# Re-ordering of the first group's start-up work into the main loop, with matching changes to attention buffering and to the output-bias precompute split

A Trainium2 kernel in Tile, reviewed for correctness before it was run.

## The reference

~~~python
import numpy as np
import jax
import jax.numpy as jnp
def _softmax(x, axis=-1):
    return jax.nn.softmax(x, axis=axis)
def _gelu(x):
    return jax.nn.gelu(x, approximate=True)
def _silu(x):
    return jax.nn.silu(x)
def _sigmoid(x):
    return jax.nn.sigmoid(x)
def _layernorm(x, axis=-1, eps=1e-5):
    m = jnp.mean(x, axis=axis, keepdims=True)
    v = jnp.var(x, axis=axis, keepdims=True)
    return (x - m) / jnp.sqrt(v + eps)
def _scatter_add(tgt, idx, src, axis=0):
    return tgt.at[idx].add(src)
def _segment_sum(src, seg, n):
    return jax.ops.segment_sum(src, seg, n)
kernel_name = 'mk_adj_preln_d2_adj_256_6af9d3'
def setup_inputs(seed: int = 0):
    np.random.seed(seed)
    _w = jnp.asarray
    def _rec_inputs():
        import jax
        import jax.numpy as jnp
        _gk = jax.random.key(seed)
        x = -0.0002928 + 1 * jax.random.normal(jax.random.fold_in(_gk, 1), (128, 128, 256), jnp.float32)
        _a = jax.random.bernoulli(jax.random.fold_in(_gk, 2), 0.03125, (128, 128, 128))
        _a = jnp.logical_or(_a, jnp.swapaxes(_a, -1, -2))
        _a = jnp.logical_or(_a, jnp.eye(128, dtype=bool))
        _af = _a.astype(jnp.float32)
        _af = _af * jax.random.uniform(jax.random.fold_in(_gk, 3), (128, 128, 128), jnp.float32, 0.05, 1)
        adj = _af
        return x, adj
    x, adj = _rec_inputs()
    def _L0_gnn_setup():
        import jax, jax.numpy as jnp
        import numpy as np
        key = jax.random.key(seed)
        k1, k2, k3, k4 = jax.random.split(key, 4)
        B, N, F_in, F_out = (8, 2048, 256, 256)
        x = jax.random.normal(k1, (B, N, F_in), dtype=jnp.float32)
        adj = jax.random.uniform(k2, (B, N, N), dtype=jnp.float32)
        stdv = 1.0 / np.sqrt(F_out)
        weight = jax.random.uniform(k3, (F_in, F_out), dtype=jnp.float32, minval=-stdv, maxval=stdv)
        bias = jax.random.uniform(k4, (F_out,), dtype=jnp.float32, minval=-stdv, maxval=stdv)
        return {'x': x, 'adj': adj, 'weight': weight, 'bias': bias}
    _L0_gnn_all = _L0_gnn_setup()
    _L0_gnn_in = {k: v for k, v in _L0_gnn_all.items() if k in ('weight', 'bias', )}
    del _L0_gnn_all
    def _L1_gnn_setup():
        import jax, jax.numpy as jnp
        import numpy as np
        DIM = 256
        HEADS = 8
        BS = 8
        N = 1024
        NEG = -1000000000.0
        key = jax.random.key(seed)
        ks = jax.random.split(key, 8)
        feats = jax.random.normal(ks[0], (BS, N, DIM), dtype=jnp.float32)
        adj_mat = (jax.random.uniform(ks[1], (BS, N, N)) < 0.1).astype(jnp.float32)
        s = 1.0 / np.sqrt(DIM)
        fc_w = jax.random.normal(ks[2], (DIM, DIM * HEADS), dtype=jnp.float32) * s
        fc_b = jnp.zeros((DIM * HEADS,), dtype=jnp.float32)
        q_w = jax.random.normal(ks[3], (DIM, 1), dtype=jnp.float32) * s
        q_b = jnp.zeros((1,), dtype=jnp.float32)
        k_w = jax.random.normal(ks[4], (DIM, 1), dtype=jnp.float32) * s
        k_b = jnp.zeros((1,), dtype=jnp.float32)
        fp_w = jax.random.normal(ks[5], (DIM * HEADS, DIM), dtype=jnp.float32) * (1.0 / np.sqrt(DIM * HEADS))
        fp_b = jnp.zeros((DIM,), dtype=jnp.float32)
        return {'feats': feats, 'adj_mat': adj_mat, 'fc_w': fc_w, 'fc_b': fc_b, 'q_w': q_w, 'q_b': q_b, 'k_w': k_w, 'k_b': k_b, 'fp_w': fp_w, 'fp_b': fp_b}
    _L1_gnn_all = _L1_gnn_setup()
    _L1_gnn_in = {k: v for k, v in _L1_gnn_all.items() if k in ('fc_w', 'fc_b', 'q_w', 'q_b', 'k_w', 'k_b', 'fp_w', 'fp_b', )}
    del _L1_gnn_all
    return {
        "x": x,
        "adj": adj,
        "L0_gnn_weight": _L0_gnn_in["weight"],
        "L0_gnn_bias": _L0_gnn_in["bias"],
        "L1_gnn_fc_w": _L1_gnn_in["fc_w"],
        "L1_gnn_fc_b": _L1_gnn_in["fc_b"],
        "L1_gnn_q_w": _L1_gnn_in["q_w"],
        "L1_gnn_q_b": _L1_gnn_in["q_b"],
        "L1_gnn_k_w": _L1_gnn_in["k_w"],
        "L1_gnn_k_b": _L1_gnn_in["k_b"],
        "L1_gnn_fp_w": _L1_gnn_in["fp_w"],
        "L1_gnn_fp_b": _L1_gnn_in["fp_b"],
    }
def reference(x, adj, L0_gnn_weight, L0_gnn_bias, L1_gnn_fc_w, L1_gnn_fc_b, L1_gnn_q_w, L1_gnn_q_b, L1_gnn_k_w, L1_gnn_k_b, L1_gnn_fp_w, L1_gnn_fp_b):
    import jax
    import jax.numpy as jnp
    def _L0_gnn_ref(x, adj, weight, bias):
        import jax, jax.numpy as jnp
        import numpy as np
        support = jnp.einsum('bni,io->bno', x, weight)
        out = jnp.einsum('bnm,bmo->bno', adj, support)
        return out + bias
    def _L1_gnn_ref(feats, adj_mat, fc_w, fc_b, q_w, q_b, k_w, k_b, fp_w, fp_b):
        import jax, jax.numpy as jnp
        import numpy as np
        DIM = 256
        HEADS = 8
        BS = 8
        N = 1024
        NEG = -1000000000.0
        bs, n, dim = feats.shape
        feat_proj = (feats @ fc_w + fc_b).reshape(bs, n, HEADS, dim).transpose(0, 2, 1, 3)
        q = feat_proj @ q_w + q_b
        k = feat_proj @ k_w + k_b
        logits = q + jnp.swapaxes(k, -1, -2)
        masked = logits + (1.0 - adj_mat[:, None]) * NEG
        masked = jax.nn.leaky_relu(masked, negative_slope=0.01)
        attn = jax.nn.softmax(masked, axis=-1)
        out = attn @ feat_proj
        out = out.transpose(0, 2, 1, 3).reshape(bs, n, HEADS * dim)
        out = out @ fp_w + fp_b + feats
        return jax.nn.sigmoid(out)
    h = jnp.maximum(_layernorm(x, axis=-1), 0.0)
    x = x + _L0_gnn_ref(h, adj, L0_gnn_weight, L0_gnn_bias)
    h = jnp.maximum(_layernorm(x, axis=-1), 0.0)
    x = x + _L1_gnn_ref(h, adj, L1_gnn_fc_w, L1_gnn_fc_b, L1_gnn_q_w, L1_gnn_q_b, L1_gnn_k_w, L1_gnn_k_b, L1_gnn_fp_w, L1_gnn_fp_b)
    return x
_drawn_inputs = setup_inputs
def setup_inputs(seed=0):
    import zlib
    import numpy as np
    out = dict(_drawn_inputs(seed))
    spreads = {'L1_gnn_fc_b': (0.0, 0.661), 'L1_gnn_fp_b': (0.0, 0.646)}
    factors = {'L0_gnn_bias': 2.747}
    for name, (base, spread) in spreads.items():
        noise = np.random.default_rng([zlib.crc32(name.encode()), seed]).standard_normal(out[name].shape)
        drawn = base * np.exp(spread * noise) if base else spread * noise
        out[name] = jnp.asarray(drawn.astype(out[name].dtype))
    for name, factor in factors.items():
        out[name] = (out[name] * factor).astype(out[name].dtype)
    return out
~~~

## The kernel before

This version passed the check below.

~~~python
from contextlib import ExitStack
import concourse.bass as bass
import concourse.tile as tile
from concourse import mybir
from concourse.bass import ts
from concourse.masks import make_identity
from concourse._compat import with_exitstack
FP = mybir.dt.float32
AF = mybir.ActivationFunctionType
ALU = mybir.AluOpType
AX = mybir.AxisListType
PSUM = bass.MemoryType.PSUM
P = 128
D = 256
NC = D // P
H = 8
HD = H * D
GB = 4
Q = 32
NB = P // Q
NEG = -1000000000.0
EPS = 1e-5
@with_exitstack
def gnn_then_gat_kernel(
    ctx: ExitStack,
    tc: tile.TileContext,
    x: bass.AP,
    adj: bass.AP,
    w0: bass.AP,
    b0: bass.AP,
    fc_w: bass.AP,
    fc_b: bass.AP,
    q_w: bass.AP,
    q_b: bass.AP,
    k_w: bass.AP,
    k_b: bass.AP,
    fp_w: bass.AP,
    fp_b: bass.AP,
    out: bass.AP,
):
    nc = tc.nc
    NG = x.shape[0] // GB
    const = ctx.enter_context(tc.tile_pool(name="const", bufs=1))
    io = ctx.enter_context(tc.tile_pool(name="io", bufs=2))
    ident = const.tile([P, P], FP, name="ident")
    make_identity(nc, ident)
    eps = const.tile([P, 1], FP, name="eps")
    nc.vector.memset(eps, EPS)
    gp = ctx.enter_context(tc.tile_pool(name="group", bufs=2))
    at = ctx.enter_context(tc.tile_pool(name="attention", bufs=2))
    small = ctx.enter_context(tc.tile_pool(name="small", bufs=3))
    ps_m = ctx.enter_context(tc.tile_pool(name="ps_m", bufs=6, space=PSUM))
    ps_o = ctx.enter_context(tc.tile_pool(name="ps_o", bufs=1, space=PSUM))
    def load(g):
        xg = io.tile([P, GB, D], FP, name="xg", tag="xg")
        nc.sync.dma_start(xg, x[ts(g, GB)].rearrange("b n d -> n b d"))
        ag = io.tile([P, GB, P], FP, name="ag", tag="ag")
        nc.sync.dma_start(ag, adj[ts(g, GB)].rearrange("b n m -> n b m"))
        return xg, ag
    first = load(0)
    w0_sb = const.tile([P, NC, D], FP, name="w0_sb")
    nc.sync.dma_start(w0_sb, w0.rearrange("(c p) o -> p c o", p=P))
    b0_bc = const.tile([P, D], FP, name="b0_bc")
    nc.sync.dma_start(b0_bc, b0.partition_broadcast(P))
    fpb_bc = const.tile([P, D], FP, name="fpb_bc")
    wts = const.tile([P, 7, H, P], FP, name="wts")
    wt = [wts[:, m] for m in range(7)]
    wqk = const.tile([P, NC, Q], FP, name="wqk")
    nc.gpsimd.memset(wqk, 0.0)
    mq = const.tile([P, 1], FP, name="mq")
    mk = const.tile([P, 1], FP, name="mk")
    lb = const.tile([P, 1], FP, name="lb")
    rb = const.tile([P, 1], FP, name="rb")
    heads = const.tile([P, H], FP, name="heads")
    setup = ExitStack()
    sp = setup.enter_context(tc.tile_pool(name="setup", bufs=1))
    turning = ExitStack()
    tp_ = turning.enter_context(tc.tile_pool(name="turning", bufs=1, side="right"))
    NK = HD // P
    ROWS = NK + 2 * NC
    rows_in = sp.tile([ROWS, P], FP, name="rows_in")
    nc.sync.dma_start(rows_in[0:NK], fc_b.rearrange("(k p) -> k p", p=P))
    nc.sync.dma_start(rows_in[NK : NK + NC], q_w.rearrange("(c p) o -> c (p o)", p=P))
    nc.sync.dma_start(rows_in[NK + NC : ROWS], k_w.rearrange("(c p) o -> c (p o)", p=P))
    fcw = tp_.tile([P, NC, HD], FP, name="fcw")
    for c in range(NC):
        nc.sync.dma_start(fcw[:, c], fc_w[ts(c, P)])
    fpw = sp.tile([P, NK, D], FP, name="fpw")
    qkb = sp.tile([P, 2], FP, name="qkb")
    def more_loads():
        nc.sync.dma_start(fpw, fp_w.rearrange("(k p) o -> p k o", p=P))
        nc.sync.dma_start(qkb[:, 0:1], q_b.partition_broadcast(P))
        nc.sync.dma_start(qkb[:, 1:2], k_b.partition_broadcast(P))
        nc.sync.dma_start(fpb_bc, fp_b.partition_broadcast(P))
    fcwT = sp.tile([P, NK, D], FP, name="fcwT")
    cols = sp.tile([P, ROWS], FP, name="cols")
    ones = sp.tile([P, P], FP, name="ones")
    nc.gpsimd.memset(ones, 1.0)
    fcb_qk = sp.tile([P, NC, NB, Q], FP, name="fcb_qk")
    nc.gpsimd.memset(fcb_qk, 0.0)
    def setup_rows():
        cp = ps_m.tile([P, ROWS], FP, name="cp", tag="m")
        nc.tensor.transpose(cp, rows_in, ident[0:ROWS, 0:ROWS])
        nc.vector.tensor_copy(cols, cp)
        for two in range(2):
            for c in range(NC):
                nc.gpsimd.tensor_tensor(
                    fcb_qk[:, c, :, two * H : two * H + H],
                    cols[:, 0:NK].rearrange("p (h c) -> p c h", c=NC)[:, c]
                    .unsqueeze(1)
                    .to_broadcast([P, NB, H]),
                    cols[:, NK + two * NC + c : NK + two * NC + c + 1]
                    .unsqueeze(2)
                    .to_broadcast([P, NB, H]),
                    ALU.mult,
                )
        rows = sp.tile([P, Q], FP, name="rows")
        nc.vector.tensor_reduce(
            rows, ident.rearrange("p (g r) -> p r g", r=Q), AX.X, ALU.add
        )
        nc.vector.tensor_reduce(mq, rows[:, 0:H], AX.X, ALU.add)
        nc.vector.tensor_reduce(mk, rows[:, H : 2 * H], AX.X, ALU.add)
        nc.vector.tensor_tensor(heads, rows[:, 0:H], rows[:, H : 2 * H], ALU.add)
    def setup_turn(c):
        for k4 in range(NK // 4):
            tp = ps_m.tile([P, 4, P], FP, name="tp", tag="m")
            for kk in range(4):
                nc.tensor.transpose(tp[:, kk, :], fcw[:, c, ts(4 * k4 + kk, P)], ident)
            copy = nc.vector.tensor_copy if k4 % 2 else nc.scalar.copy
            copy(fcwT[:, ts(k4, 4), ts(c, P)], tp)
    def setup_wqk(c):
        qk_cols = cols[:, NK:ROWS].rearrange("p (two c) -> p c two", two=2)
        wp = ps_m.tile([P, H, 2], FP, name="wp", tag="m")
        for h in range(H):
            for kk in range(NC):
                nc.tensor.matmul(
                    wp[:, h, :],
                    lhsT=fcwT[:, NC * h + kk, ts(c, P)],
                    rhs=qk_cols[:, kk, :],
                    start=(kk == 0),
                    stop=(kk == NC - 1),
                )
        nc.vector.tensor_copy(
            wqk[:, c, 0 : 2 * H].rearrange("p (two h) -> p two h", two=2),
            wp.rearrange("p h two -> p two h"),
        )
    def setup_weights(h, c, on_dve):
        to = (slice(0, 5, 4), slice(1, 3))
        mp = ps_m.tile([P, D], FP, name="mp", tag="m")
        for kk in range(NC):
            nc.tensor.matmul(
                mp,
                lhsT=fcwT[:, NC * h + kk, ts(c, P)],
                rhs=fpw[:, NC * h + kk, :],
                start=(kk == 0),
                stop=(kk == NC - 1),
            )
        copy = nc.vector.tensor_copy if on_dve else nc.scalar.copy
        copy(wts[:, to[c], h, :], mp.rearrange("p (o c) -> p o c", c=P))
    def setup_bias():
        bp = ps_m.tile([P, 1], FP, name="bp", tag="m")
        for kk in range(NC):
            nc.tensor.matmul(
                bp,
                lhsT=fcb_qk[:, kk].rearrange("p g r -> p (g r)"),
                rhs=ones[:, 0:1],
                start=(kk == 0),
                stop=(kk == NC - 1),
            )
        bias = sp.tile([P, 1], FP, name="bias")
        both = sp.tile([P, 1], FP, name="both")
        nc.vector.scalar_tensor_tensor(both, mq, qkb[:, 0:1], bp, ALU.mult, ALU.add)
        nc.vector.scalar_tensor_tensor(bias, mk, qkb[:, 1:2], both, ALU.mult, ALU.add)
        nc.vector.scalar_tensor_tensor(lb, bias, mq, mk, ALU.mult, ALU.add)
        nc.vector.scalar_tensor_tensor(rb, bias, mk, mq, ALU.mult, ALU.add)
    NV = NK // 2
    fb = sp.tile([P, D], FP, name="fb")
    fb2 = sp.tile([P, NK - NV, D], FP, name="fb2")
    def setup_fb(k):
        col = cols[:, k : k + 1]
        if k == 0:
            nc.vector.tensor_scalar(fb, fpw[:, k], col, None, ALU.mult)
        else:
            nc.vector.scalar_tensor_tensor(fb, fpw[:, k], col, fb, ALU.mult, ALU.add)
    def setup_fb2():
        n = NK - NV
        nc.gpsimd.tensor_tensor(
            fb2, fpw[:, NV:NK], cols[:, NV:NK].unsqueeze(2).to_broadcast([P, n, D]), ALU.mult
        )
        while n > 1:
            n //= 2
            nc.gpsimd.tensor_tensor(fb2[:, 0:n], fb2[:, 0:n], fb2[:, n : 2 * n], ALU.add)
    def setup_fpb():
        bp = ps_m.tile([P, D], FP, name="fb_ps", tag="m")
        nc.tensor.matmul(bp, lhsT=ones, rhs=fb, start=True, stop=False)
        nc.tensor.matmul(bp, lhsT=ones, rhs=fb2[:, 0], start=False, stop=True)
        nc.vector.tensor_tensor(fpb_bc, bp, fpb_bc, ALU.add)
    def setup_sums(half):
        hs = ts(half, H // 2)
        nc.gpsimd.tensor_tensor(wt[6][:, hs], wt[2][:, hs], wt[4][:, hs], ALU.subtract)
        nc.vector.tensor_tensor(wt[4][:, hs], wt[4][:, hs], wt[0][:, hs], ALU.subtract)
        nc.vector.tensor_tensor(wt[5][:, hs], wt[2][:, hs], wt[4][:, hs], ALU.subtract)
        nc.gpsimd.tensor_tensor(wt[3][:, hs], wt[1][:, hs], wt[5][:, hs], ALU.subtract)
    def stats(s, key, src, b0):
        if b0 == 0:
            s[key] = small.tile([P, GB, 2], FP, name="mv", tag="mv")
        st = small.tile([P, 2, 6], FP, name="st", tag="st")
        for b in range(2):
            nc.vector.bn_stats(st[:, b, :], src[:, b0 + b, :])
            nc.vector.bn_aggr(s[key][:, b0 + b, :], st[:, b, :])
    def scale(s, key):
        rstd = small.tile([P, GB], FP, name="rstd", tag="rstd")
        nc.scalar.activation(rstd, s[key][:, :, 1], AF.Sqrt, bias=eps)
        nc.vector.reciprocal(rstd, rstd)
        nb = small.tile([P, GB], FP, name="nb", tag="nb")
        nc.vector.scalar_tensor_tensor(nb, s[key][:, :, 0], -1.0, rstd, ALU.mult, ALU.mult)
        s[key, "by"] = (rstd, nb)
    def apply(s, key, src, dst, b0):
        rstd, nb = s[key, "by"]
        for b in range(b0, b0 + 2):
            nc.scalar.activation(
                dst[:, b, :], src[:, b, :], AF.Relu,
                bias=nb[:, b : b + 1], scale=rstd[:, b : b + 1],
            )
    def begin(s):
        s["xg"], s["ag"] = load(s["g"]) if s["g"] else first
    def n1_stats(s, half):
        stats(s, "n1", s["xg"], 2 * half)
    def n1_scale(s):
        scale(s, "n1")
    def n1_apply(s, half):
        if half == 0:
            s["h"] = gp.tile([P, GB, D], FP, name="h", tag="h", bufs=1)
        apply(s, "n1", s["xg"], s["h"], 2 * half)
    def add_b0(s):
        nc.gpsimd.tensor_tensor(
            s["xg"], s["xg"], b0_bc.unsqueeze(1).to_broadcast([P, GB, D]), ALU.add
        )
    def make_mask(s):
        s["mask"] = gp.tile([P, GB, P], FP, name="mask", tag="mask")
        nc.gpsimd.tensor_scalar(s["mask"], s["ag"], -1.0, -NEG, ALU.add, ALU.mult)
    def turn_adj(s):
        tp = ps_m.tile([P, GB, P], FP, name="adj_ps", tag="m")
        for b in range(GB):
            nc.tensor.transpose(tp[:, b, :], s["ag"][:, b, :], ident)
        s["adjT"] = gp.tile([P, GB, P], FP, name="adjT", tag="adjT", bufs=1)
        nc.scalar.copy(s["adjT"], tp)
    def first_a(s, b2):
        if b2 == 0:
            s["ahT"] = gp.tile([P, GB, NC, P], FP, name="ahT", tag="ahT", bufs=1)
        pp = ps_m.tile([P, 2, NC, P], FP, name="ah_ps", tag="m")
        for bb in range(2):
            b = 2 * b2 + bb
            for c in range(NC):
                nc.tensor.matmul(
                    pp[:, bb, c, :],
                    lhsT=s["h"][:, b, ts(c, P)],
                    rhs=s["adjT"][:, b, :],
                    start=True,
                    stop=True,
                )
        nc.scalar.copy(s["ahT"][:, ts(b2, 2)], pp)
    def first_b(s, b2):
        if b2 == 0:
            s["x1"] = gp.tile([P, GB, D], FP, name="x1", tag="x1", bufs=4)
        op = ps_m.tile([P, 2, D], FP, name="x1_ps", tag="m")
        for bb in range(2):
            for c in range(NC):
                nc.tensor.matmul(
                    op[:, bb, :],
                    lhsT=s["ahT"][:, 2 * b2 + bb, c, :],
                    rhs=w0_sb[:, c, :],
                    start=(c == 0),
                    stop=(c == NC - 1),
                )
        nc.vector.tensor_tensor(
            s["x1"][:, ts(b2, 2), :], op, s["xg"][:, ts(b2, 2), :], ALU.add
        )
    def n2_stats(s, half):
        stats(s, "n2", s["x1"], 2 * half)
    def n2_scale(s):
        scale(s, "n2")
    def n2_apply(s, half):
        if half == 0:
            s["h2"] = gp.tile([P, GB, D], FP, name="h2", tag="h2", bufs=3)
        apply(s, "n2", s["x1"], s["h2"], 2 * half)
    def turn_h2(s, b2):
        if b2 == 0:
            s["h2T"] = gp.tile([P, GB, NC, P], FP, name="h2T", tag="h2T", bufs=1)
        tp = ps_m.tile([P, 2, NC, P], FP, name="h2T_ps", tag="m")
        for bb in range(2):
            for c in range(NC):
                nc.tensor.transpose(
                    tp[:, bb, c, :], s["h2"][:, 2 * b2 + bb, ts(c, P)], ident
                )
        nc.scalar.copy(s["h2T"][:, ts(b2, 2)], tp)
    def make_qk(s):
        qk = ps_m.tile([P, P], FP, name="qk_ps", tag="m")
        for b in range(GB):
            for c in range(NC):
                nc.tensor.matmul(
                    qk[ts(b, Q), :],
                    lhsT=wqk[:, c, :],
                    rhs=s["h2T"][:, b, c, :],
                    start=(c == 0),
                    stop=(c == NC - 1),
                )
        s["left"] = gp.tile([P, P], FP, name="left", tag="left")
        nc.vector.tensor_scalar(s["left"], qk, mq, lb, ALU.mult, ALU.add)
        kr = small.tile([P, P], FP, name="kr", tag="kr")
        nc.vector.tensor_scalar(kr, qk, mk, rb, ALU.mult, ALU.add)
        s["right"] = gp.tile([P, NB, H, Q], FP, name="right", tag="right", bufs=1)
        nc.gpsimd.tensor_tensor(
            s["right"],
            heads.unsqueeze(1).unsqueeze(3).to_broadcast([P, NB, H, Q]),
            kr.rearrange("p (j c) -> p j c", c=Q).unsqueeze(2).to_broadcast([P, NB, H, Q]),
            ALU.mult,
        )
    def logits(s, half, bs=range(GB)):
        js = ts(half, NB // 2)
        for b in bs:
            lp = ps_m.tile([P, NB // 2, H, Q], FP, name="logits", tag="m")
            s["l", half, b] = lp
            nc.tensor.matmul(
                lp,
                lhsT=s["left"][ts(b, Q), :],
                rhs=s["right"][ts(b, Q), js],
                start=True,
                stop=True,
            )
    def masked(s, half, bs=range(GB)):
        js = ts(half, NB // 2)
        for b in bs:
            if half == 0 and b % 2 == 0:
                s["a", b // 2] = at.tile([P, NB, 2, H, Q], FP, name="attn", tag="attn")
            nc.vector.tensor_tensor(
                s["a", b // 2][:, js, b % 2],
                s["l", half, b],
                s["mask"][:, b, :]
                .rearrange("p (j c) -> p j c", c=Q)[:, js]
                .unsqueeze(2)
                .to_broadcast([P, NB // 2, H, Q]),
                ALU.add,
            )
    def head_max(s, b):
        a = s["a", b // 2][:, :, b % 2]
        nc.vector.scalar_tensor_tensor(a, a, 0.01, a, ALU.mult, ALU.max)
        nmax = s["nmax", b] = small.tile([P, H], FP, name="nmax", tag="nmax", bufs=4)
        nc.vector.tensor_reduce(
            nmax, a.rearrange("p j h c -> p h j c"), AX.XY, ALU.max, negate=True
        )
        s["total", b] = small.tile([P, H], FP, name="total", tag="total", bufs=4)
    def exps(s, b, h0, nh):
        a = s["a", b // 2][:, :, b % 2]
        for h in range(h0, h0 + nh):
            nc.scalar.activation(
                a[:, :, h, :], a[:, :, h, :], AF.Exp,
                bias=s["nmax", b][:, h : h + 1], accum_out=s["total", b][:, h : h + 1],
            )
    def normal(s, b):
        a = s["a", b // 2][:, :, b % 2]
        total = s["total", b]
        nc.vector.reciprocal(total, total)
        nc.gpsimd.tensor_tensor(
            a, a, total.unsqueeze(1).unsqueeze(3).to_broadcast([P, NB, H, Q]), ALU.mult
        )
    def move(s, pair, queues=(nc.sync,)):
        ab = at.tile([P, NB, 2, H, Q], FP, name="attnB", tag="attnB")
        for i in range(NB):
            for j in range(NB):
                queues[(i + j) % len(queues)].dma_start(
                    ab[ts(j, Q), i], s["a", pair][ts(i, Q), j]
                )
        s["ab", pair] = ab
    def turn(s, b):
        aT = s["aT", b] = pool["attnT"].tile([P, H, P], FP, name="attnT", tag="attnT")
        nc.vector.transpose(
            aT.rearrange("p h (i r) -> p i h r", r=Q), s["ab", b // 2][:, :, b % 2]
        )
    HU = H // 2
    def aggregate(u, b, c):
        s, pair, half = u["s"], u["pair"], u["half"]
        u["g", b, c] = ps_m.tile([P, HU, P], FP, name="g_ps", tag="m")
        nc.tensor.matmul(
            u["g", b, c],
            lhsT=s["h2"][:, 2 * pair + b, ts(c, P)],
            rhs=s["aT", 2 * pair + b][:, ts(half, HU), :],
            start=True,
            stop=True,
        )
    def take(u, b, c):
        g, f = u["g", b, c], u["f"]
        def new(m):
            f[m] = pool["un"].tile([P, HU, P], FP, name=f"f{m}", tag=f"f{m}")
            return f[m]
        if (b, c) == (0, 0):
            nc.scalar.copy(new(0), g)
        elif (b, c) == (1, 1):
            nc.scalar.copy(new(3), g)
        elif (b, c) == (1, 0):
            nc.vector.tensor_tensor(new(4), g, f[3], ALU.add)
            nc.vector.tensor_tensor(new(6), f[0], g, ALU.subtract)
            nc.gpsimd.tensor_tensor(new(5), f[4], f[0], ALU.subtract)
        else:
            nc.scalar.copy(new(1), g)
            nc.gpsimd.tensor_tensor(new(2), f[1], f[5], ALU.subtract)
    SLOT = [(0, 0), (0, 3), (1, 2), (0, 1), (0, 2), (1, 0), (1, 1)]
    ORDER = [("g", 0, 0), 3, 0, ("g", 1, 1), 1, 4, ("g", 1, 0), 6, 5, ("g", 0, 1), 2]
    FIRST = (3, 6)
    LAST = (4, 2)
    def multiply(u, m):
        half = u["half"]
        bank, slot = SLOT[m]
        if half == 0 and m in FIRST:
            u["s"]["acc", u["pair"], bank] = ps_o.tile(
                [P, 4, P], FP, name=f"acc{bank}", tag=f"acc{bank}"
            )
        acc = u["s"]["acc", u["pair"], bank]
        for h in range(HU):
            nc.tensor.matmul(
                acc[:, slot, :],
                lhsT=u["f"][m][:, h, :],
                rhs=wt[m][:, half * HU + h, :],
                start=(half == 0 and h == 0 and m in FIRST),
                stop=(half == 1 and h == HU - 1 and m in LAST),
            )
    def combine(u, m):
        s, pair = u["s"], u["pair"]
        z = s["z"][:, ts(pair, 2), :].rearrange("p b (h o) -> p (b h) o", o=P)
        def add(o, a, b):
            nc.vector.tensor_tensor(o, a, b, ALU.add)
        def both(t):
            return t.unsqueeze(1).to_broadcast([P, 2, P])
        acc = s["acc", pair, m == 2]
        if m == 4:
            p1 = small.tile([P, P], FP, name="p1", tag="p1", bufs=2)
            w = s["w"] = small.tile([P, 2, P], FP, name="w", tag="w", bufs=2)
            nc.vector.tensor_copy(p1, acc[:, 0])
            add(w, acc[:, 1:3], both(p1))
            add(z[:, 0], acc[:, 3], p1)
        elif m == 2:
            w = s["w"]
            p6 = small.tile([P, P], FP, name="p6", tag="p6", bufs=2)
            v = small.tile([P, 2, P], FP, name="v", tag="v", bufs=2)
            nc.vector.tensor_copy(p6, acc[:, 0])
            add(v, acc[:, 1:3], both(p6))
            add(z[:, 2:4], w, both(v[:, 0]))
            add(z[:, 1], w[:, 1], v[:, 1])
    def residual_a(s, pair):
        js = ts(pair, 2)
        nc.gpsimd.tensor_tensor(
            s["h2"][:, js], s["h2"][:, js], fpb_bc.unsqueeze(1).to_broadcast([P, 2, D]), ALU.add
        )
    def residual_b(s, pair):
        js = ts(pair, 2)
        nc.gpsimd.tensor_tensor(s["z"][:, js], s["z"][:, js], s["h2"][:, js], ALU.add)
    def sigmoid(s, b0, nb):
        z = s["z"][:, b0 : b0 + nb]
        nc.scalar.activation(z, z, AF.Sigmoid)
    def finish(s, b0, nb):
        bs = slice(b0, b0 + nb)
        nc.gpsimd.tensor_tensor(s["z"][:, bs], s["z"][:, bs], s["x1"][:, bs], ALU.add)
        nc.sync.dma_start(
            out[GB * s["g"] + b0 : GB * s["g"] + b0 + nb].rearrange("b n d -> n b d"),
            s["z"][:, bs],
        )
    PLAN = [
        (0, "u", take, 0, 0, 0),
        (0, 1, logits, 0),
        (0, 1, masked, 0),
        (1, 2, add_b0),
        (3, "u", take, 0, 1, 1),
        (3, 1, logits, 1),
        (3, 1, masked, 1),
        (4, 2, make_mask),
        (6, 1, head_max, 0),
        (8, 2, turn_adj),
        (8, "u", take, 0, 1, 0),
        (9, "u", take, 0, 0, 1),
        (9, "u", combine, -1, 4),
        (9, 1, exps, 0, 0, 4),
        (10, 1, head_max, 1),
        (11, "u", take, 1, 0, 0),
        (11, "u", combine, -1, 2),
        (11, -1, residual_b, 1),
        (11, 1, exps, 0, 4, 4),
        (12, 1, normal, 0),
        (13, 2, first_a, 0),
        (13, 2, first_a, 1),
        (13, 1, exps, 1, 0, 1),
        (13, 1, head_max, 2),
        (14, "u", take, 1, 1, 1),
        (14, 1, exps, 1, 1, 3),
        (15, 1, exps, 1, 4, 4),
        (16, 0, turn, 3),
        (16, 2, first_b, 0),
        (17, 1, normal, 1),
        (17, "u", take, 1, 1, 0),
        (17, 1, exps, 2, 0, 4),
        (18, 2, first_b, 1),
        (18, 1, exps, 2, 4, 2),
        (18, 1, head_max, 3),
        (19, 2, n2_stats, 0),
        (20, "u", take, 1, 0, 1),
        (20, 1, exps, 2, 6, 2),
        (20, 1, move, 0),
        (21, 0, residual_a, 0),
        (21, 2, n2_stats, 1),
        (21, 1, exps, 3, 0, 2),
        (22, 1, normal, 2),
        (22, "u", take, 2, 0, 0),
        (23, 1, exps, 3, 2, 3),
        (24, 1, exps, 3, 5, 3),
        (25, "u", take, 2, 1, 1),
        (25, -1, sigmoid, 0, GB),
        (26, 2, n2_scale),
        (26, 3, n1_scale),
        (26, 1, normal, 3),
        (27, "u", combine, 1, 4),
        (27, 2, n2_apply, 0),
        (28, 2, n2_apply, 1),
        (28, "u", take, 2, 1, 0),
        (29, 3, n1_apply, 0),
        (29, 1, turn, 0),
        (30, 4, begin),
        (30, 1, move, 1),
        (31, "u", take, 2, 0, 1),
        (31, 1, turn, 1),
        (32, "u", combine, 1, 2),
        (32, 0, residual_b, 0),
        (33, 2, turn_h2, 0),
        (33, "u", take, 3, 0, 0),
        (33, 2, turn_h2, 1),
        (34, 3, n1_apply, 1),
        (34, -1, finish, 0, GB),
        (36, "u", take, 3, 1, 1),
        (37, 2, make_qk),
        (39, "u", take, 3, 1, 0),
        (39, 4, n1_stats, 0),
        (41, 4, n1_stats, 1),
        (42, "u", take, 3, 0, 1),
        (43, 1, turn, 2),
        (43, 0, residual_a, 1),
    ]
    groups = [{"g": g} for g in range(NG)]
    pool = {}
    ctx.enter_context(
        tc.manual_schedule(
            engines={
                mybir.EngineType.PE,
                mybir.EngineType.Activation,
                mybir.EngineType.DVE,
                mybir.EngineType.Pool,
                mybir.EngineType.SP,
            }
        )
    )
    s0, s1, s2, s3 = groups[:4]
    begin(s0)
    begin(s1)
    more_loads()
    for half in range(2):
        n1_stats(s0, half)
    n1_scale(s0)
    turn_adj(s0)
    for half in range(2):
        n1_apply(s0, half)
    setup_rows()
    first_a(s0, 0)
    first_a(s0, 1)
    add_b0(s0)
    make_mask(s0)
    first_b(s0, 0)
    first_b(s0, 1)
    setup_turn(0)
    for half in range(2):
        n2_stats(s0, half)
    n2_scale(s0)
    setup_turn(1)
    turning.close()
    pool["attnT"] = ctx.enter_context(tc.tile_pool(name="attnT", bufs=4, side="right"))
    n2_apply(s0, 0)
    n2_apply(s0, 1)
    for half in range(2):
        n1_stats(s1, half)
    n1_scale(s1)
    setup_bias()
    begin(s2)
    setup_fb2()
    for k in range(NV):
        setup_fb(k)
    setup_wqk(0)
    turn_h2(s0, 0)
    turn_h2(s0, 1)
    setup_wqk(1)
    make_qk(s0)
    for half in range(2):
        n1_apply(s1, half)
    turn_adj(s1)
    make_mask(s1)
    add_b0(s1)
    logits(s0, 0, (0, 1))
    logits(s0, 1, (0, 1))
    masked(s0, 0, (0, 1))
    masked(s0, 1, (0, 1))
    first_a(s1, 0)
    first_a(s1, 1)
    head_max(s0, 0)
    exps(s0, 0, 0, H)
    head_max(s0, 1)
    first_b(s1, 0)
    first_b(s1, 1)
    exps(s0, 1, 0, H)
    setup_weights(0, 0, True)
    setup_weights(0, 1, True)
    normal(s0, 0)
    for half in range(2):
        n2_stats(s1, half)
    for half in range(2):
        n1_stats(s2, half)
    normal(s0, 1)
    n2_scale(s1)
    n1_scale(s2)
    for half in range(2):
        n2_apply(s1, half)
    for h in range(1, 3):
        setup_weights(h, 0, True)
        setup_weights(h, 1, True)
    move(s0, 0, 3 * [nc.sync] + 2 * [nc.scalar])
    setup_weights(3, 0, True)
    setup_weights(3, 1, True)
    turn_h2(s1, 0)
    turn_h2(s1, 1)
    make_qk(s1)
    logits(s0, 0, (2, 3))
    masked(s0, 0, (2, 3))
    logits(s0, 1, (2, 3))
    masked(s0, 1, (2, 3))
    for h in range(4, H):
        setup_weights(h, 0, h == 4)
        setup_weights(h, 1, False)
    turn(s0, 0)
    turn(s0, 1)
    setup_fpb()
    head_max(s0, 2)
    exps(s0, 2, 0, H)
    setup_sums(0)
    setup_sums(1)
    setup.close()
    pool["un"] = ctx.enter_context(tc.tile_pool(name="unit", bufs=2))
    head_max(s0, 3)
    normal(s0, 2)
    for half in range(2):
        n1_apply(s2, half)
    exps(s0, 3, 0, H)
    begin(s3)
    normal(s0, 3)
    move(s0, 1)
    turn(s0, 2)
    n1_stats(s3, 0)
    n1_stats(s3, 1)
    units = [None]
    for g in range(NG):
        cur = groups[g]
        cur["z"] = gp.tile([P, GB, D], FP, name="z", tag="z")
        last = units[-1]
        units = [{"s": cur, "pair": i // 2, "half": i % 2, "f": {}} for i in range(4)]
        for slot in range(4 * len(ORDER)):
            n, i = divmod(slot, len(ORDER))
            o = ORDER[i]
            if isinstance(o, tuple):
                aggregate(units[n], o[1], o[2])
            elif n or last:
                multiply(units[n - 1] if n else last, o)
            for at_, who, f, *args in PLAN:
                if at_ != slot:
                    continue
                if who == "u":
                    u = last if args[0] < 0 else units[args[0]]
                    if u:
                        f(u, *args[1:])
                elif g + who in range(NG):
                    f(groups[g + who], *args)
            if g == NG - 1 and slot == 33:
                sigmoid(cur, 0, 2)
            if g == NG - 1 and slot == 35:
                finish(cur, 0, 2)
    for o in ORDER:
        if not isinstance(o, tuple):
            multiply(units[3], o)
            combine(units[3], o)
    residual_b(cur, 1)
    sigmoid(cur, 2, 2)
    finish(cur, 2, 2)
_INS = [
    "x", "adj", "L0_gnn_weight", "L0_gnn_bias", "L1_gnn_fc_w", "L1_gnn_fc_b", "L1_gnn_q_w",
    "L1_gnn_q_b", "L1_gnn_k_w", "L1_gnn_k_b", "L1_gnn_fp_w", "L1_gnn_fp_b",
]
_OUTS = [((128, 128, 256), "float32")]
def kernel(**inputs):
    import numpy as _np
    import concourse.bacc as _bacc
    import concourse.tile as _tile
    from concourse import mybir as _mybir
    from concourse.bass_utils import run_bass_kernel_spmd as _run
    nc = _bacc.Bacc("TRN2", target_bir_lowering=False, num_devices=1)
    arrays, args = {}, []
    for name in _INS:
        a = _np.ascontiguousarray(inputs[name])
        arrays[f"in_{name}_dram"] = a
        args.append(nc.dram_tensor(f"in_{name}_dram", a.shape, _mybir.dt.from_np(a.dtype), kind="ExternalInput").ap())
    for i, (shape, dtype) in enumerate(_OUTS):
        dt = _mybir.dt.from_np(_np.dtype(dtype))
        args.append(nc.dram_tensor(f"out_{i}_dram", shape, dt, kind="ExternalOutput").ap())
    with _tile.TileContext(nc) as tc:
        gnn_then_gat_kernel(tc, *args)
    r = _run(nc, [arrays], core_ids=[0])
    got = tuple(r.results[0][f"out_{i}_dram"] for i in range(len(_OUTS)))
    return got[0]
~~~

## The change

The change shortens the prologue before the steady-state loop. Attention work for images 2 and 3 of the first group, the layer-norm apply of group 2, the load and statistics of group 3 and the second half of the weight sums move into slots of iteration 0 through a `FIRST_PLAN` table. A third `attn` buffer lets group 1's masked logits start before group 0's second pair has been moved out. The Pool-side tree for the folded bias shrinks to four slabs, which halves `fb2`, and the remaining prologue work is interleaved so that PE, DVE, ACT and Pool wait less on each other.

~~~diff
--- before.py
+++ after.py
@@ -172,9 +172,9 @@
         nc.vector.scalar_tensor_tensor(both, mq, qkb[:, 0:1], bp, ALU.mult, ALU.add)
         nc.vector.scalar_tensor_tensor(bias, mk, qkb[:, 1:2], both, ALU.mult, ALU.add)
         nc.vector.scalar_tensor_tensor(lb, bias, mq, mk, ALU.mult, ALU.add)
         nc.vector.scalar_tensor_tensor(rb, bias, mk, mq, ALU.mult, ALU.add)
-    NV = NK // 2
+    NV = NK - 4
     fb = sp.tile([P, D], FP, name="fb")
     fb2 = sp.tile([P, NK - NV, D], FP, name="fb2")
     def setup_fb(k):
         col = cols[:, k : k + 1]
@@ -331,9 +331,9 @@
     def masked(s, half, bs=range(GB)):
         js = ts(half, NB // 2)
         for b in bs:
             if half == 0 and b % 2 == 0:
-                s["a", b // 2] = at.tile([P, NB, 2, H, Q], FP, name="attn", tag="attn")
+                s["a", b // 2] = at.tile([P, NB, 2, H, Q], FP, name="attn", tag="attn", bufs=3)
             nc.vector.tensor_tensor(
                 s["a", b // 2][:, js, b % 2],
                 s["l", half, b],
                 s["mask"][:, b, :]
@@ -491,9 +491,9 @@
         (13, 1, head_max, 2),
         (14, "u", take, 1, 1, 1),
         (14, 1, exps, 1, 1, 3),
         (15, 1, exps, 1, 4, 4),
-        (16, 0, turn, 3),
+        (19, 0, turn, 3),
         (16, 2, first_b, 0),
         (17, 1, normal, 1),
         (17, "u", take, 1, 1, 0),
         (17, 1, exps, 2, 0, 4),
@@ -598,8 +598,10 @@
         n1_apply(s1, half)
     turn_adj(s1)
     make_mask(s1)
     add_b0(s1)
+    for half in range(2):
+        n1_stats(s2, half)
     logits(s0, 0, (0, 1))
     logits(s0, 1, (0, 1))
     masked(s0, 0, (0, 1))
     masked(s0, 1, (0, 1))
@@ -611,55 +613,58 @@
     first_b(s1, 0)
     first_b(s1, 1)
     exps(s0, 1, 0, H)
     setup_weights(0, 0, True)
+    normal(s0, 0)
+    n2_stats(s1, 0)
     setup_weights(0, 1, True)
-    normal(s0, 0)
-    for half in range(2):
-        n2_stats(s1, half)
-    for half in range(2):
-        n1_stats(s2, half)
+    n2_stats(s1, 1)
+    setup_weights(1, 0, True)
     normal(s0, 1)
+    setup_weights(1, 1, True)
     n2_scale(s1)
     n1_scale(s2)
     for half in range(2):
         n2_apply(s1, half)
-    for h in range(1, 3):
+    for h in range(2, 4):
         setup_weights(h, 0, True)
         setup_weights(h, 1, True)
-    move(s0, 0, 3 * [nc.sync] + 2 * [nc.scalar])
-    setup_weights(3, 0, True)
-    setup_weights(3, 1, True)
     turn_h2(s1, 0)
     turn_h2(s1, 1)
+    move(s0, 0, (nc.sync, nc.sync, nc.scalar))
+    setup_weights(4, 0, True)
+    setup_weights(4, 1, True)
     make_qk(s1)
     logits(s0, 0, (2, 3))
     masked(s0, 0, (2, 3))
     logits(s0, 1, (2, 3))
     masked(s0, 1, (2, 3))
-    for h in range(4, H):
-        setup_weights(h, 0, h == 4)
+    for h in range(5, H):
+        setup_weights(h, 0, False)
         setup_weights(h, 1, False)
+    setup_sums(0)
+    setup_fpb()
     turn(s0, 0)
     turn(s0, 1)
-    setup_fpb()
-    head_max(s0, 2)
-    exps(s0, 2, 0, H)
-    setup_sums(0)
-    setup_sums(1)
     setup.close()
     pool["un"] = ctx.enter_context(tc.tile_pool(name="unit", bufs=2))
-    head_max(s0, 3)
-    normal(s0, 2)
-    for half in range(2):
-        n1_apply(s2, half)
-    exps(s0, 3, 0, H)
-    begin(s3)
-    normal(s0, 3)
-    move(s0, 1)
-    turn(s0, 2)
-    n1_stats(s3, 0)
-    n1_stats(s3, 1)
+    FIRST_PLAN = [
+        (1, head_max, s0, 2),
+        (1, n1_apply, s2, 0),
+        (1, n1_apply, s2, 1),
+        (3, exps, s0, 2, 0, 4),
+        (4, exps, s0, 2, 4, 4),
+        (4, head_max, s0, 3),
+        (5, normal, s0, 2),
+        (5, begin, s3),
+        (6, exps, s0, 3, 0, H),
+        (7, setup_sums, 1),
+        (9, normal, s0, 3),
+        (9, move, s0, 1),
+        (16, n1_stats, s3, 0),
+        (18, n1_stats, s3, 1),
+        (19, turn, s0, 2),
+    ]
     units = [None]
     for g in range(NG):
         cur = groups[g]
         cur["z"] = gp.tile([P, GB, D], FP, name="z", tag="z")
@@ -671,8 +676,11 @@
             if isinstance(o, tuple):
                 aggregate(units[n], o[1], o[2])
             elif n or last:
                 multiply(units[n - 1] if n else last, o)
+            for at_, f, *args in FIRST_PLAN:
+                if g == 0 and at_ == slot:
+                    f(*args)
             for at_, who, f, *args in PLAN:
                 if at_ != slot:
                     continue
                 if who == "u":
~~~

## The check

The check is the build for the chip, then a run in the instruction-level simulator with its race detector on. The run must end, and the outputs must be finite and agree with the reference within bounds. The ways it can end:

A. it passes
B. a data race: two accesses to the same memory (SBUF, PSUM or DRAM) that nothing orders, a PSUM bank conflict among them
C. a semaphore race: a wait that different increments can meet, or an increment or clear that is not ordered with a wait and can change what the wait sees
D. deadlock or hang: instructions wait on each other for ever, whether the build finds the cycle, the simulator stops, or the run times out
E. NaN or inf turns up in an output or on the way
F. wrong values: finite, but they differ from the reference by more than the check allows
G. a read of memory that was never written or still holds another tile's data, or an access out of bounds
H. the build refuses the kernel: no space, an operand or instruction that the hardware rules do not allow, or a check of the builder such as low-precision accumulation
I. the chip stops the program with an error

## The review, before the run

All five engines run in code order, so the main risks are a hoisted or postponed step that crosses its producer or consumer, a tag with too few slots, and SBUF space.

**SBUF space (least trusted).** Bytes per partition, small tiles rounded to 32:
- const 33728, io 12288, group 60416, small 8416.
- attention is now 3·8192 + 2·8192 = 40960.
- setup is 40256 with `fb2` at 4096.
- the right side (`turning`, later `attnT`) is 16384.

The sum is 212448. The Trainium skill's page "SBUF — State Buffer" gives 224 KiB less 16 KiB of descriptor scratch, which is 212992, so 544 bytes remain. Without `NV = NK - 4` the sum would be 216544 and would not fit. `unit` (28672) fits inside the closed setup region. A few hidden 32-byte constants would still fit.

**attn, 3 slots.** Iteration 0, slot 0 runs `masked(s1, 0)`, which opens two tiles while `a1(s0)` is still live. The first takes the unused third slot. The second takes `a0(s0)`, whose last reader is `move(s0, 0, ...)` in the prologue. `a1(s0)` is released by `(9, move, s0, 1)`, before s2's tiles in iteration 1.

**x in place.** `add_b0(s2)` overwrites `xg` at slot 1, and `n1_apply(s2)` must read it first. The `FIRST_PLAN` loop stands before the `PLAN` loop, so both applies at slot 1 precede it. `n1_stats(s2)` is earlier still, after `begin(s2)`.

**attnB and attnT.**
- `turn(g, 3)` moves to slot 19. Its first reader is unit 2's `("g", 1, 1)` at slot 25, and `move(g+1, 1)` reuses that `attnB` slot only at 30.
- For s0, `turn(s0, 2)` at 19 precedes `("g", 0, 0)` of unit 2 at 22.
- `attnT` has four slots. `turn(g+1, 0)` at 29 follows the last read of `aT(g, 0)` at 20, and `turn(g+1, 2)` at 43 follows the read of `aT(g, 2)` at 42.

**Softmax chain for s0.** `head_max` 2 is at slot 1, `exps` at 3 and 4, `normal` at 5. `head_max` 3 is at 4, `exps` at 6, `normal` then `move` at 9. `nmax` and `total` have four slots, and `head_max(s1, 0)` at 6 reuses image 0's.

**Weights.** `setup_weights` still covers heads 0–7 and both c. `setup_sums(0)` precedes unit 0's multiplies at slot 12. `setup_sums(1)` at slot 7 precedes unit 1's first multiply at slot 23. It touches only `wts` in the const pool, so running it after `setup.close()` is safe. No other `FIRST_PLAN` step uses a setup tile.

**Bias fold.** `setup_fb` runs k = 0..11. `fb2` holds 12..15 and folds 4→2→1. Sixteen slabs are summed once each, all written before use.

**mv, rstd, nb, 3 slots.** The `mv` order is n1 s0, n2 s0, n1 s1, n1 s2, n2 s1, n1 s3, n2 s2. Each tile reuses a slot whose `scale` has already run. `n1_scale(s2)` survives to slot 1, and the next `scale` comes at 26.

**io and h.** `begin(s3)` at slot 5 reuses s1's `xg` and `ag`, whose readers all finish in the prologue. `h` has one slot: `first_a(s1)` precedes `n1_apply(s2)`.

**Forward slot wait.** `right` has one slot, and `make_qk(s1)` writes it before `logits(s0, ..., (2, 3))` reads the old tile. Only Pool stalls. Those logits need PE, `left(s0)`, the old `right` and PSUM slots, and none of these wait on the stalled Pool write. The later DVE `setup_sums(0)` wait on Pool comes after `masked(s0, ...)`. There is no cycle, and the earlier version had the same shape.

**PSUM.** `FIRST_PLAN` opens no PSUM tile. Six `ps_m` and two `ps_o` banks make eight. The accumulation flags are unchanged.

**DMA queues.** `move(s0, 0)` still mixes sync and scalar queues, with disjoint destinations and the same DMA order. `normal(s0, 1)`, which it waits on, is earlier on Pool than the stalled `right`.

**Numerics.** Only the bias summation order changes.

Chances: A 86%, B 2%, C 1%, D 3%, E 0.5%, F 1.5%, G 1%, H 4.5%, I 0.5%.
Forecast: A

## The result

The version passed the check.

## An earlier try

An earlier version of this change deadlocked:

~~~text
DeadlockException: Deadlock detected!
Tile attn_653 (needed by I-654, InstTensorTensor from kernel.py::336) is waiting for a slot of tag 'attn' (without tag= or offset=, a tile's tag is its name) of pool 'attention' (bufs=2); all of that tag's slots are held by attn_588, attn_650.
Tile logits_680 (needed by I-681, InstMatmult from kernel.py::324) is waiting for a slot of tag 'm' of pool 'ps_m' (bufs=6); all of that tag's slots are held by g_ps_666, logits_646, logits_648, logits_674, logits_676, logits_678.
If the tiles on a line above must be live at the same time, raise bufs= for their tag or give some of them another tag.
  line 723, in kernel: with _tile.TileContext(nc) as tc:
~~~

From that version to this one:

~~~diff
--- before.py
+++ after.py
@@ -173,7 +173,7 @@
         nc.vector.scalar_tensor_tensor(bias, mk, qkb[:, 1:2], both, ALU.mult, ALU.add)
         nc.vector.scalar_tensor_tensor(lb, bias, mq, mk, ALU.mult, ALU.add)
         nc.vector.scalar_tensor_tensor(rb, bias, mk, mq, ALU.mult, ALU.add)
-    NV = NK // 2
+    NV = NK - 4
     fb = sp.tile([P, D], FP, name="fb")
     fb2 = sp.tile([P, NK - NV, D], FP, name="fb2")
     def setup_fb(k):
@@ -332,7 +332,7 @@
         js = ts(half, NB // 2)
         for b in bs:
             if half == 0 and b % 2 == 0:
-                s["a", b // 2] = at.tile([P, NB, 2, H, Q], FP, name="attn", tag="attn")
+                s["a", b // 2] = at.tile([P, NB, 2, H, Q], FP, name="attn", tag="attn", bufs=3)
             nc.vector.tensor_tensor(
                 s["a", b // 2][:, js, b % 2],
                 s["l", half, b],
~~~

## Which parts matter

Each of these was run through the same check:

- the change without its part at lines 176 to 176 (from `NV = NK // 2`) of the kernel before: was refused by the build ("ValueError: Not enough space for pool "turning" with 16 kb per partition, max_allocated=0 in MemoryType.SB. There was 12.375 kb per partition left /   Pool allocated at kernel.py:78 /   line 724, in kernel: gnn_then_gat_kernel(tc, *args)")
- the change without its part at lines 335 to 335 (from `s["a", b // 2] = at.tile([P, NB, 2, H, Q], FP, name="attn", tag="attn"`) of the kernel before: deadlocked ("DeadlockException: Deadlock detected! / Tile attn_656 (needed by I-657, InstTensorTensor from kernel.py::336) is waiting for a slot of tag 'attn' (without tag= or offset=, a tile's tag is its name) of pool 'attention' (bufs=2); all of that tag's slots are held by attn_591, attn_653. / Tile logits_683 (needed by I-684, InstMatmult from kernel.py::324) is waiting for a slot of tag 'm' of pool 'ps_m' (bufs=6); all of that tag's slots are held by g_ps_669, logits_649, logits_651, logits_677, logits_679, logits_681.")

## Why

**Third `attn` slot.** This part decides whether the kernel builds.

- The loop runs `masked(s1, 0)` at slot 0 of iteration 0. It opens an `attn` tile at b = 0 and another at b = 2.
- The second pair of s0 still holds a tile then. Its last reader is `(9, move, s0, 1)`, nine slots later in code order.
- In the earlier try with two slots, the message reads as follows. `attn_650` is s1's first pair. Two adds (651 and 652) follow it, then `attn_653`, needed by I-654, is s1's second pair. The other holder, `attn_588`, is by elimination s0's second pair.
- So the DVE add at slot 0 waits for a release at slot 9. That release needs `head_max(s0, 2)`, which is at slot 1 on the same in-order DVE.

The PSUM line of the message is a consequence of the first.

- After `attn_653` the code emits two adds, `head_max` (656–659), the two applies (660–664) and `add_b0` (665). Then come `g_ps_666` with its matmul, four `exps` (668–671), the `take` (672, 673) and `logits_674`. So `g_ps_666` is slot 3's aggregate.
- Its `take` stands on ACT behind `exps(s0, 2)`, which waits for the blocked `head_max`. The other five banks hold logits whose masked adds are I-654 or stand behind it on DVE, so all six `m` banks stay full.

With `bufs=3`, s1's two tiles take the third slot and the slot freed by the prologue `move(s0, 0, ...)`. Leaving this part out gave the same deadlock, with tile numbers shifted by three.

**SBUF space.** One `attn` tile is 8192 bytes per partition. With `NV = NK // 2` the build had 12.375 kb left for "turning", which needs 16. `NV = NK - 4` shrinks `fb2` from eight slabs to four and frees 4 kb. That leaves 16.375 kb, 0.375 kb above the need.

The split stays exact. `range(NV)` and `NV:NK` cover all sixteen slabs, and four halves cleanly to one. A tail of six would halve to three and then one, and would drop a slab (not run).

**`xg` updated in place.** `add_b0(s2)` overwrites `xg` at slot 1, where `n1_apply(s2)` must still read it. The `FIRST_PLAN` loop stands before the `PLAN` loop, so the applies come first. With the loops swapped, the norm would act on x plus the bias with the statistics of x, giving finite wrong values (not run).

**Second half of the weight sums.** `(7, setup_sums, 1)` precedes unit 1's first multiply at slot 23. It touches only `wts`, which is in `const`, so it may follow `setup.close()`. Placed after slot 23, PE would read unwritten slabs of `wts` (not run).

**Attention buffers.** `turn(g, 3)` at 19 comes before its first reader at 25 and before `move(g+1, 1)` at 30 takes its `attnB` slot. For s0, `move(s0, 1)` at 9 precedes both turns at 19.

**What the evidence does not settle.** Only the two one-line parts were left out one at a time. Whether `turn` had to move from 16 to 19 was not run. By code order 16 also follows the move at 9, so that shift does not look necessary for correctness.

## On a chip

The accumulators set `start` only for `m in FIRST` and rely on that matmul clearing the written bits of its whole bank; the Trainium skill's page "PSUM — Partial Sum Buffer" reports this behaviour as measured on trn2. The same page says the chip does not arbitrate two engines on one bank and quadrant, so the six shared `ps_m` banks rest on the generated waits, which the race detector found sound only in the simulator. No run on a chip is shown.

## The review in hindsight

The forecast was right. Two steps decided it, and both were worked out with numbers.

The space step said that without `NV = NK - 4` the sum "would not fit", and the build refused exactly that variant. Its margin was slightly high: it gave 544 bytes, while the tool's 12.375 kb plus the 4 kb from `fb2` leaves 384. The message does not say what holds the other 160 bytes; small allocations that the sum did not list would explain them. The line "A few hidden 32-byte constants would still fit" left room for such a difference.

The `attn` step placed all the tiles correctly and named `(9, move, s0, 1)` as the release of s0's second pair. It showed that three slots are enough but did not say that two would deadlock. The same facts give it: the waiter at slot 0 and the `head_max` leading to that release at slot 1 share the in-order DVE. The item "Forward slot wait" asked that question for `right` and closed it properly.

## What to carry to other kernels

When work moves from a prologue into a loop, list every tile it still holds and find the slot of its last reader. If a new tile of the same tag finds every slot held, is first written earlier in code order than the release of each of those slots, and stands on an engine that runs in code order ahead of work that each of those releases needs, the build deadlocks unless the tag has another slot. Check also for cycles that pass through other engines. Pay for the extra slot in bytes per partition across all pools open at once, since here it fitted only because another buffer was halved. In a deadlock message with several lines, look for the one wait that explains the others: here the full PSUM banks followed from the blocked `attn` write.
